# A change to a kernel

A Trainium2 kernel in raw Bass. Each change is traced through the code before it is run; then its result is given, and at the end why.

## The inputs

From the reference program:

~~~python
kernel_name = 'mk_flamingo_gated_d1_seqx_r4_28e059'
~~~

The reference program's inputs, by name, type and shape:

~~~text
x: float32 [16, 256, 512]
ctx_2048: float32 [16, 256, 512]
g_xattn: float32 [1]
g_ffn: float32 [1]
L0_xattn_time_decay: float32 [512]
L0_xattn_time_first: float32 [512]
L0_ffn_router: float32 [512, 8]
L0_ffn_w_up_gate: float32 [8, 512, 704]
L0_ffn_w_down: float32 [8, 352, 512]
L0_ffn_shared_w_up_gate: float32 [512, 2816]
L0_ffn_shared_w_down: float32 [1408, 512]
~~~

## The kernel

This version passes the check below. Parts that the changes do not touch are left out, as marked.

~~~python
from contextlib import ExitStack
import concourse.bass as bass
from concourse import mybir
F32, F16, U32 = mybir.dt.float32, mybir.dt.float16, mybir.dt.uint32
ALU, ACT, AX = mybir.AluOpType, mybir.ActivationFunctionType, mybir.AxisListType
P = 128
BATCH, STEPS, D = 16, 256, 512
KT = D // P
TILES = BATCH * STEPS // P
GT = 4
GROUPS = TILES // GT
NTOK = TILES * P
SEG = P + 1
E, TOPK, I, J = 8, 2, 352, 1408
# ... lines 15 to 19 left out
IM = [min(P, I - P * m) for m in range(IT)]
JT = J // P
EPS = 1e-5
WS = 2.0 ** 7
HS = 2.0 ** 4
TRASH = E * CAP
SLOTS = JT + GT
WCH = 2 * KT + IT
# ... lines 28 to 33 stand in the diff
    with es:
        def sb(name, shape, dt):
            return es.enter_context(nc.sbuf_tensor(name, shape, dt))
        def pb(name, shape):
            return es.enter_context(nc.psum_tensor(name, shape, F32))
        def sem(name):
            return es.enter_context(nc.semaphore(name))
        xln_d = nc.dram_tensor("xln_d", (NTOK, D), F32, kind="Internal").ap()
        slot_out_d = nc.dram_tensor("slot_out_d", (E * CAP, D), F32, kind="Internal").ap()
        slot_tok_d = nc.dram_tensor("slot_tok_d", (TRASH + TOPK * NTOK, 1), F32, kind="Internal").ap()
        acc = sb("acc", [P, TILES * D], F32)
        wreg = sb("wreg", [P, JT * 3 * 1024], F16)
        hreg = sb("hreg", [P, JT * 2 * 512], F16)
# ... lines 47 to 49 left out
        sU = wreg[:, 0:JT * 2048].rearrange("p (m g h k c) -> p m g h k c", m=JT, g=2, h=2, k=KT)
        sD = wreg[:, JT * 2048:JT * 3072].rearrange("p (j h c) -> p j h c", j=JT, h=2)
        hh = hreg[:, :].rearrange("p (j h t) -> p j h t", j=JT, h=2)
# ... lines 53 to 59 left out
        ctxb = [carve(D) for _ in range(2)]
        kbuf = carve(D)
        ek = carve(D)
        xln = [carve(D) for _ in range(2)]
        scan_in = carve(2 * KT * SEG).rearrange("p (n k s) -> p n k s", n=2, k=KT)
        scan_out = carve(2 * KT * SEG).rearrange("p (n k s) -> p n k s", n=2, k=KT)
        nd = carve(2 * D).rearrange("p (n k t) -> p n k t", n=2, k=KT)
# ... lines 67 to 73 left out
        wst = [carve(D) for _ in range(2)]
# ... lines 75 to 87 left out
        rowid = sb("rowid", [P, TILES], F32)
# ... lines 89 to 100 left out
        topv = sb("topv", [P, TILES * 2], F32)
        topi = sb("topi", [P, TILES * 2], F32)
        wcomb = sb("wcomb", [P, TOPK, TILES], F32)
        cslot = sb("cslot", [P, TILES * 2], U32)
# ... lines 105 to 117 left out
        valid = sb("valid", [P, 2, TILES], F32)
        wtmp = sb("wtmp", [P, 2, TILES], F32)
# ... lines 120 to 123 left out
        PT = pb("PT", [P, 512])
# ... lines 125 to 130 left out
        bn1 = sem("bn1"); var1 = sem("var1"); rstd1 = sem("rstd1")
        k_norm = sem("k_norm"); k_turned = sem("k_turned"); v_turned = sem("v_turned"); v_used = sem("v_used")
        ek_ready = sem("ek_ready"); k1_ready = sem("k1_ready"); k2_ready = sem("k2_ready")
        kv_steps = sem("kv_steps"); nd_ready = sem("nd_ready")
        carried = sem("carried"); scanned = sem("scanned"); summed = sem("summed")
        rcp_done = sem("rcp_done"); y_done = sem("y_done"); y_turned = sem("y_turned"); x2_done = sem("x2_done")
        bn2 = sem("bn2"); var2 = sem("var2"); rstd2 = sem("rstd2"); xln_ready = sem("xln_ready")
        xln_stored = [sem(f"xln_stored{r}") for r in range(2)]
        x_turned = sem("x_turned"); xhi_ready = sem("xhi_ready"); xlo_ready = sem("xlo_ready")
        logits_ready = sem("logits_ready"); logits_taken = sem("logits_taken"); top_steps = sem("top_steps")
        wu_in = [sem(f"wu_in{r}") for r in range(4)]
        wd_in = [sem(f"wd_in{r}") for r in range(3)]
        wu_hi = sem("wu_hi"); wu_lo = sem("wu_lo"); wd_hi = sem("wd_hi"); wd_sc = sem("wd_sc"); wd_lo = sem("wd_lo")
# ... lines 144 to 146 left out
        rsteps = sem("rsteps"); pos_ready = sem("pos_ready"); wsteps = sem("wsteps"); tr_steps = sem("tr_steps")
# ... lines 148 to 156 left out
        edown_ready = sem("edown_ready"); ostaged = sem("ostaged")
        ostored = [sem(f"ostored{r}") for r in range(2)]
        cidx_copied = sem("cidx_copied")
        crows = [sem(f"crows{r}") for r in range(4)]
        cfirst = sem("cfirst"); combined = sem("combined"); out_stored = sem("out_stored")
        def acc_tile(c):
            return acc[:, bass.ds(c * D, D)]
        block = es.enter_context(nc.Block())
# ... lines 165 to 174 stand in the diff
                sp.dma_start(acc_tile(c), x_rows[bass.ds(c * P, P), :]).then_inc(in_loaded[r], 16)
                sp.dma_start(ctxb[r], ctx_rows[bass.ds(c * P, P), :]).then_inc(in_loaded[r], 16)
            def attn_group(g, last=False):
                for k in range(GT):
                    c = GT * g + k
                    sp.wait_ge(v_turned, c + 1)
                    if not (last and k >= GT - 2):
                        load_tile(c + 2, k % 2)
                    sp.wait_ge(xln_ready, c + 1)
                    sp.dma_start(xln_d[bass.ds(c * P, P), :], xln[k % 2]).then_inc(xln_stored[k % 2], 16)
# ... lines 185 to 188 left out
            with sp.Fori(0, GROUPS - 1) as n:
                attn_group(n)
            attn_group(GROUPS - 1, last=True)
            sp.wait_ge(slots_sent, 16 * TOPK * TILES)
            sp.dma_start(tokt, slot_tok_d[0:E * CAP, :].rearrange("(a b) o -> a (b o)", b=P)).then_inc(slots_back, 16)
            def load_chunk(e, p, q):
                w = WCH * e + q
                r = (p + q) % 2
                if isinstance(e, int) and w < 2:
                    sp.wait_ge(xlo_ready, TILES)
# ... lines 199 to 212 left out
            with sp.Fori(1, E // 2) as i:
# ... lines 214 to 216 left out
            with sp.Fori(0, GROUPS) as n:
# ... lines 218 to 220 left out
            sp.wait_ge(out_stored, 16 * GROUPS)
            for r in range(2):
                sp.wait_ge(ostored[r], 16 * (E * EC + 1))
                sp.wait_ge(xln_stored[r], 16 * TILES // 2)
            sp.wait_ge(slots_sent, 16 * TOPK * TILES)
        @block.gpsimd
        def _(pool):
# ... lines 228 to 241 left out
            chain(pool.iota(rowid[:, :], pattern=[[P, TILES]], base=0, channel_multiplier=1,
# ... lines 243 to 250 left out
            def wait_alone(s, v):
                pool.wait_ge(s, v)
                pool.sem_inc(pool_waits, 1)
            def inv_std(n, done_v, done_r, c):
                pool.wait_ge(done_v, c + 1)
                pool.tensor_tensor(rstd[:, n:n + 1], ve[:, n:n + 1], mhalf[:, :], ALU.pow).then_inc(done_r, 1)
            def factors(c, k, first):
                ekv = ek.rearrange("p (k t) -> p k t", k=KT)
                pool.wait_ge(ek_ready, c + 1)
                if not (first and k == 0):
                    pool.wait_ge(scanned, c)
                pool.tensor_tensor(scan_in[:, 1, :, 1:SEG], ekv, e12[:, 0, :].unsqueeze(2).to_broadcast([P, KT, P]),
                                   ALU.mult).then_inc(k1_ready, 1)
                if not (first and k == 0):
                    pool.wait_ge(y_done, c)
                pool.tensor_tensor(nd[:, 1], ekv, e12[:, 1, :].unsqueeze(2).to_broadcast([P, KT, P]),
                                   ALU.mult).then_inc(k2_ready, 1)
            def add_states(c):
                pool.wait_ge(nd_ready, c + 1)
                pool.wait_ge(scanned, c + 1)
                pool.tensor_tensor(nd, nd, scan_out[:, :, :, 0:P], ALU.add).then_inc(summed, 1)
            def send_slots(g, t):
                for k in range(TOPK):
                    pool.indirect_dma_start(
                        out=slot_tok_d, out_offset=bass.IndirectOffsetOnAxis(ap=sidx[:, 2 * t + k:2 * t + k + 1], axis=0),
                        in_=stok[:, t:t + 1], in_offset=None).then_inc(slots_sent, 16)
# ... lines 277 to 303 stand in the diff
            pool.wait_ge(gidx_ready, 1)
            pool.wait_ge(hlo_ready, JT * (GROUPS - 1))
            for r in range(2):
                pool.wait_ge(xln_stored[r], 16 * TILES // 2)
            def gather_expert(e, p, first):
                pool.tensor_copy(eidx[:, p, :], gidx[:, bass.ds(ET * e, ET)]).then_inc(eidx_ready, 1)
                wait_alone(eidx_ready, e + 1)
                for s in range(ET):
# ... lines 312 to 318 left out
            with pool.Fori(1, E // 2) as i:
# ... lines 320 to 333 left out
            with pool.Fori(1, GROUPS) as n:
# ... lines 335 to 338 left out
        def _(act):
# ... lines 340 to 344 left out
            ug_v = s_ug.rearrange("(k p) (g m c) -> p g m k c", p=P, g=2, m=JT)
# ... lines 346 to 363 left out
            def split_down_hi(m):
# ... lines 365 to 368 left out
                if m >= 1 and m + 2 < JT:
                    act.wait_ge(wd_lo, m)
                    load_d(m + 2)
            def split_up_hi(m):
                act.wait_ge(wu_in[m % 4], 32 * (m // 4 + 1))
                act.activation(sU[:, m, :, 0], sst_u[:, m % 4], ACT.Copy, scale=WS).then_inc(wu_hi, 1)
                if m >= 1 and m + 3 < JT:
                    act.wait_ge(wu_lo, m)
                    load_u(m + 3)
# ... lines 378 to 384 stand in the diff
                act.wait_ge(x_turned, c + 1)
                act.activation(xT[:, par, 0, :, k * P:(k + 1) * P], PT[:, :].rearrange("p (k t) -> p k t", k=KT),
                               ACT.Copy).then_inc(xhi_ready, 1)
            def shared_hidden(g, gpar, m):
                n = JT * g + m
                r = (gpar + m) % 2
                act.wait_ge(up_ready, n + 1)
                if m >= 2:
                    act.wait_ge(hlo_ready, n - 1)
# ... lines 394 to 418 stand in the diff
                w = WCH * e + q
                r = (p + q) % 2
                act.wait_ge(ew_in[r], 16 * (WCH * half + (WCH * p + q) // 2 + 1))
                if q < 2 * KT:
                    act.activation(eU[p][:, q % 2, 0, q // 2], wst[r][:, 0:I], ACT.Copy, scale=WS).then_inc(ew_hi, 1)
                else:
                    j = q - 2 * KT
                    act.activation(eD[p][0:IM[j], j, 0], wst[r][0:IM[j], :], ACT.Copy, scale=WS).then_inc(ew_hi, 1)
            def gather_hi(e, p, j):
                cc = EC * e + j
                for t in range(2):
                    act.wait_ge(xg_turned, 2 * cc + t + 1)
                    if not (isinstance(e, int) and cc < 2):
                        act.wait_ge(eup_ready, IT * (cc - 1))
                    T = (PT, PR)[t]
                    act.activation(xgT[:, (p + j) % 2, 0, :, t * P:(t + 1) * P],
                                   T[:, :].rearrange("p (k t) -> p k t", k=KT), ACT.Copy).then_inc(xg_hi, 1)
            def expert_hidden(e, p, j, m):
# ... lines 437 to 441 left out
                if not (isinstance(e, int) and n < 2):
# ... lines 443 to 455 left out
            def expert(e, p, half, last=False):
                for j in range(EC):
                    for m in range(IT):
                        q = IT * j + m
                        if not last and q < WCH:
# ... lines 461 to 463 left out
                        elif not last:
# ... lines 465 to 467 left out
                    elif not last:
# ... lines 469 to 472 left out
            act.wait_ge(down_added, TILES - GT)
# ... lines 474 to 477 left out
            with act.Fori(0, E // 2 - 1) as i:
                expert(2 * i, 0, i)
                expert(2 * i + 1, 1, i)
            expert(E - 2, 0, E // 2 - 1)
            expert(E - 1, 1, E // 2 - 1, last=True)
            group(GROUPS - 1, None, 1)
        @block.tensor
        def _(pe):
            def turn(dst, src):
# ... lines 487 to 575 stand in the diff
            pe.wait_ge(rlo, 1)
# ... lines 577 to 587 stand in the diff
                    s = 2 * j + t
                    pe.wait_ge(gathered[t], 16 * cc + 16)
                    if not isinstance(e, int) or cc > 0:
                        pe.wait_ge(xg_lo, 2 * cc)
                    T = (PT, PR)[t]
                    for kt in range(KT):
                        mm = pe.transpose(T[:, kt * P:(kt + 1) * P], xg[s % 2][:, kt * P:(kt + 1) * P], ident[:, :])
                    mm.then_inc(xg_turned, 1)
            def up_chunk(e, p, j):
# ... lines 597 to 600 left out
                for m in range(IT):
# ... lines 602 to 604 left out
                    if not (isinstance(e, int) and n < 2):
# ... lines 606 to 626 left out
            def expert(e, p, last=False):
                for j in range(EC):
                    if j + 1 < EC:
                        up_chunk(e, p, j + 1)
                    elif not last:
# ... lines 632 to 634 left out
                    elif not last:
# ... lines 636 to 638 left out
            pe.wait_ge(rsteps, R_PER * GROUPS)
            pe.transpose(PR[:, 0:E * ET], tokt, ident[0:E * ET, 0:E * ET]).then_inc(slots_turned, 1)
            pe.wait_ge(gidx_ready, 1)
            pe.wait_ge(down_added, TILES - GT)
# ... lines 643 to 645 left out
            with pe.Fori(0, E // 2 - 1) as i:
# ... lines 647 to 649 left out
            expert(E - 1, 1, last=True)
            pe.wait_ge(ostaged, ET * E)
            pe.wait_ge(ehlo_ready, IT * EC * E)
            group(GROUPS - 1, None, 1)
        @block.vector
        def _(dve):
# ... lines 656 to 662 left out
            dve.tensor_scalar(e12[:, 0, :], PR[:, 0:KT], 0.0, -1.0, ALU.max, ALU.mult).then_inc(consts, 1)
# ... lines 664 to 668 left out
            tab_step(dve.tensor_scalar(gates[:, 0:1], gates[:, 3:4], 1.0 / (WS * HS), None, ALU.mult))
            dve.wait_ge(rhi, 1)
            dve.scalar_tensor_tensor(out=rt_w[:, 1], in0=rt_f[:, :, :], scalar=WS, in1=rt_w[:, 0],
                                     op0=ALU.mult, op1=ALU.subtract).then_inc(rlo, 1)
# ... lines 673 to 675 left out
            def wait_alone(s, v):
                dve.wait_ge(s, v)
                dve.sem_inc(dve_waits, 1)
# ... lines 679 to 684 left out
            def stage_a(g, k):
                wait_alone(in_loaded[k % 2], 32 * (2 * g + k // 2 + 1))
                stats(GT * g + k, 0, bn1, var1)
            def stage_b(c, k, first):
                dve.wait_ge(rstd1, c + 1)
                if not (first and k == 0):
                    dve.wait_ge(k_turned, c)
                dve.tensor_scalar(kbuf, acc_tile(c), mv[:, 0, 0:1], rstd[:, 0:1], ALU.subtract, ALU.mult).then_inc(k_norm, 1)
            def stage_g(c, k, first):
                start = k % 2 == 0
                v = PR[:, :].rearrange("p (k t) -> p k t", k=KT)
                if start:
                    dve.memset(scan_in[:, :, :, 0], 0.0).then_inc(carried, 1)
                else:
                    dve.wait_ge(scanned, c)
                    dve.tensor_copy(scan_in[:, :, :, 0], scan_out[:, :, :, P]).then_inc(carried, 1)
                dve.wait_ge(v_turned, c + 1)
                dve.wait_ge(k1_ready, c + 1)
                dve.tensor_tensor(scan_in[:, 0, :, 1:SEG], v, scan_in[:, 1, :, 1:SEG], ALU.mult).then_inc(kv_steps, 1)
                dve.wait_ge(k2_ready, c + 1)
                if not (first and k == 0):
                    dve.wait_ge(y_turned, c)
                dve.tensor_tensor(nd[:, 0], v, nd[:, 1], ALU.mult).then_inc(kv_steps, 1)
                dve.wait_ge(carried, c + 1)
                dve.wait_ge(kv_steps, 2 * c + 2)
                if not (first and k == 0):
                    dve.wait_ge(summed, c)
                if start:
                    dve.tensor_copy(nd[:, 0, :, 0], v[:, :, 0]).then_inc(v_used, 1)
                    dve.memset(nd[:, 1, :, 0], 1.0).then_inc(nd_ready, 1)
                else:
                    dve.sem_inc(v_used, 1)
                    dve.sem_inc(nd_ready, 1)
                for n in range(2):
                    ins = dve.tensor_tensor_scan(scan_out[:, n].rearrange("p k s -> p (k s)"),
                                                 decay.rearrange("p k s -> p (k s)"),
                                                 scan_in[:, n].rearrange("p k s -> p (k s)"), 0.0, ALU.mult, ALU.add)
# ... lines 722 to 730 stand in the diff
                                         op0=ALU.mult, op1=ALU.add).then_inc(x2_done, 1)
                wait_alone(x2_done, c + 1)
                stats(c, 1, bn2, var2)
            def stage_e(g, k, first):
                c = GT * g + k
                dve.wait_ge(rstd2, c + 1)
                if not (first and k < 2):
                    dve.wait_ge(xln_stored[k % 2], 16 * (2 * g + k // 2))
                    dve.wait_ge(x_turned, c - 1)
                dve.tensor_scalar(xln[k % 2], acc_tile(c), mv[:, 1, 0:1], rstd[:, 1:2],
                                  ALU.subtract, ALU.mult).then_inc(xln_ready, 1)
            def stage_f(c, k, par):
                dve.wait_ge(xhi_ready, c + 1)
                dve.tensor_tensor(xT[:, par, 1, :, k * P:(k + 1) * P], PT[:, :].rearrange("p (k t) -> p k t", k=KT),
                                  xT[:, par, 0, :, k * P:(k + 1) * P], ALU.subtract).then_inc(xlo_ready, 1)
            def stage_r(c):
                dve.wait_ge(logits_ready, c + 1)
                dve.tensor_reduce(lt[:, :], PR[:, 0:2 * E].rearrange("p (n e) -> p e n", n=2), AX.X, ALU.add).then_inc(logits_taken, 1)
                wait_alone(logits_taken, c + 1)
                dve.max(top8[:, :], lt[:, :]).then_inc(top_steps, 1)
                wait_alone(top_steps, 4 * c + 1)
                dve.max_index(top8i[:, :], top8[:, :], lt[:, :]).then_inc(top_steps, 1)
                dve.wait_ge(top_steps, 4 * c + 2)
                dve.tensor_copy(topv[:, bass.ds(2 * c, 2)], top8[:, 0:2]).then_inc(top_steps, 1)
                dve.tensor_copy(topi[:, bass.ds(2 * c, 2)], top8i[:, 0:2]).then_inc(top_steps, 1)
            def split_up_lo(m):
                dve.wait_ge(wu_hi, m + 1)
                dve.scalar_tensor_tensor(out=sU[:, m, :, 1], in0=sst_u[:, m % 4], scalar=WS, in1=sU[:, m, :, 0],
                                         op0=ALU.mult, op1=ALU.subtract).then_inc(wu_lo, 1)
            def shared_hidden(g, gpar, m):
                n = JT * g + m
                r = (gpar + m) % 2
# ... lines 763 to 768 stand in the diff
                n = GT * g + t
                dve.wait_ge(down_ready, n + 1)
                dve.scalar_tensor_tensor(out=acc_tile(n), in0=PD[t % 2][:, :], scalar=gates[:, 0:1], in1=acc_tile(n),
                                         op0=ALU.mult, op1=ALU.add).then_inc(down_added, 1)
            def step(g, n, ins):
                ins.then_inc(rsteps, 1)
                wait_alone(rsteps, R_PER * g + n)
            def route_choices(g):
                wait_alone(top_steps, 4 * GT * (g + 1))
                for k in range(TOPK):
                    step(g, 1 + k, dve.tensor_tensor(
                        oh[:, k], topi[:, bass.ds(2 * GT * g, 2 * GT)].rearrange("p (t n) -> p n t", n=2)[:, k].unsqueeze(2)
                        .to_broadcast([P, GT, E]), iotae[:, :].unsqueeze(1).to_broadcast([P, GT, E]), ALU.is_equal))
                step(g, 3, dve.tensor_tensor(ohs[:, :, :], oh[:, 0], oh[:, 1], ALU.add))
                dve.tensor_tensor(ohx[:, 1], ohx[:, 0], ohs[:, 0], ALU.add).then_inc(rsteps, 1)
                dve.wait_ge(rsteps, R_PER * g + 4)
                dve.tensor_tensor(ohx[:, 2], ohx[:, 1], ohs[:, 1], ALU.add).then_inc(rsteps, 1)
                dve.wait_ge(rsteps, R_PER * g + 5)
                dve.tensor_tensor(ohx[:, 3], ohx[:, 2], ohs[:, 2], ALU.add).then_inc(rsteps, 1)
                dve.wait_ge(rsteps, R_PER * g + 6)
            def route_slots(g, first):
                wait_alone(pos_ready, g + 1)
                step(g, 7, dve.tensor_copy(pos[:, :, :], PR[:, 0:GT * E].rearrange("p (t e) -> p t e", e=E)))
                step(g, 8, dve.tensor_tensor(ohx[:, 0], ohx[:, 3], ohs[:, 3], ALU.add))
                for k in range(TOPK):
                    step(g, 9 + k, dve.tensor_tensor(sprod[:, k], oh[:, k], pos[:, :, :], ALU.mult))
                step(g, 11, dve.tensor_reduce(posk[:, :, :], sprod[:, :, :, :], AX.X, ALU.add))
                vg = valid[:, :, bass.ds(GT * g, GT)]
                tg = topi[:, bass.ds(2 * GT * g, 2 * GT)].rearrange("p (t n) -> p n t", n=2)
                step(g, 12, dve.tensor_scalar(vg, posk[:, :, :], float(CAP), None, ALU.is_lt))
                step(g, 13, dve.tensor_scalar(posk[:, :, :], posk[:, :, :], float(CAP - 1), None, ALU.min))
                step(g, 14, dve.scalar_tensor_tensor(out=slot[:, :, :], in0=tg, scalar=float(CAP), in1=posk[:, :, :],
                                                     op0=ALU.mult, op1=ALU.add))
                step(g, 15, dve.tensor_copy(cslot[:, bass.ds(2 * GT * g, 2 * GT)].rearrange("p (t n) -> p n t", n=2),
                                            slot[:, :, :]))
                if not first:
                    wait_alone(slots_sent, 16 * TOPK * GT * g)
                step(g, 16, dve.tensor_copy(stok[:, :], rowid[:, bass.ds(GT * g, GT)]))
                for k in range(TOPK):
                    dve.tensor_scalar(trash[:, k], stok[:, :], float(TRASH + NTOK * k), None, ALU.add).then_inc(tr_steps, 1)
                wait_alone(tr_steps, 5 * g + 2)
                dve.tensor_tensor(slot[:, :, :], slot[:, :, :], trash[:, :, :], ALU.subtract).then_inc(tr_steps, 1)
                wait_alone(tr_steps, 5 * g + 3)
                dve.tensor_tensor(slot[:, :, :], slot[:, :, :], vg, ALU.mult).then_inc(tr_steps, 1)
                wait_alone(tr_steps, 5 * g + 4)
# ... lines 814 to 843 stand in the diff
                        if s < JT:
# ... lines 845 to 859 stand in the diff
                ins.then_inc(wsteps, 1)
                dve.wait_ge(wsteps, nw[0])
            tv = topv[:, :].rearrange("p (t n) -> p n t", n=2)
            wstep(dve.tensor_tensor(wtmp[:, 0], tv[:, 1], tv[:, 0], ALU.subtract))
            wstep(dve.tensor_scalar(wtmp[:, 0], wtmp[:, 0], 1.0 / WS, None, ALU.mult))
            dve.wait_ge(exps, 5)
            wstep(dve.tensor_scalar(wtmp[:, 0], wtmp[:, 1], 1.0, None, ALU.add))
            wstep(dve.reciprocal(wcomb[:, 0, :], wtmp[:, 0]))
            wstep(dve.tensor_tensor(wcomb[:, 1, :], wcomb[:, 0, :], wtmp[:, 1], ALU.mult))
            wstep(dve.scalar_tensor_tensor(out=wcomb[:, :, :], in0=wcomb[:, :, :], scalar=gates[:, 3:4],
                                           in1=valid[:, :, :], op0=ALU.mult, op1=ALU.mult))
            def weights_lo(e, p, q):
# ... lines 872 to 874 left out
                if q < 2 * KT:
                    dve.scalar_tensor_tensor(out=eU[p][:, q % 2, 1, q // 2], in0=wst[r][:, 0:I], scalar=WS,
                                             in1=eU[p][:, q % 2, 0, q // 2], op0=ALU.mult, op1=ALU.subtract).then_inc(ew_lo, 1)
                else:
                    j = q - 2 * KT
                    dve.scalar_tensor_tensor(out=eD[p][0:IM[j], j, 1], in0=wst[r][0:IM[j], :], scalar=WS,
                                             in1=eD[p][0:IM[j], j, 0], op0=ALU.mult, op1=ALU.subtract).then_inc(ew_lo, 1)
            def gather_lo(e, p, j):
                for t in range(2):
                    dve.wait_ge(xg_hi, 2 * (EC * e + j) + t + 1)
                    T = (PT, PR)[t]
# ... lines 886 to 888 left out
            def expert_hidden(e, p, j, m):
# ... lines 890 to 893 left out
                dve.scalar_tensor_tensor(out=esr[r][0:M, :], in0=PU[r][1][0:M, 0:CH], scalar=HS / WS,
                                         in1=esr[r][0:M, :], op0=ALU.mult, op1=ALU.mult).then_inc(eh_ready, 1)
# ... lines 896 to 898 left out
            def expert(e, p, last=False):
                for j in range(EC):
                    for m in range(IT):
                        q = IT * j + m
                        if not last and q < WCH:
# ... lines 904 to 906 left out
                        elif not last:
# ... lines 908 to 910 left out
                    elif not last:
# ... lines 912 to 920 left out
            with dve.Fori(0, E // 2 - 1) as i:
# ... lines 922 to 924 left out
            expert(E - 1, 1, last=True)
            def combine(n, t):
                c = GT * n + t
                dve.wait_ge(crows[t], 32 * (n + 1))
                dve.scalar_tensor_tensor(out=acc_tile(c), in0=cg[t][:, 0, :], scalar=wcomb[:, 0, bass.ds(c, 1)],
                                         in1=acc_tile(c), op0=ALU.mult, op1=ALU.add).then_inc(cfirst, 1)
                dve.wait_ge(cfirst, c + 1)
# ... lines 932 to 937 stand in the diff
                    shared_hidden(GROUPS - 1, 1, s)
                else:
                    add_down(GROUPS - 1, s - JT)
            for t in range(GT):
                combine(GROUPS - 1, t)
_INS = ["x", "ctx_2048", "g_xattn", "g_ffn", "L0_xattn_time_decay", "L0_xattn_time_first", "L0_ffn_router",
        "L0_ffn_w_up_gate", "L0_ffn_w_down", "L0_ffn_shared_w_up_gate", "L0_ffn_shared_w_down"]
def kernel(**inputs):
# ... lines 946 to 950 left out
    for name in _INS:
        a = np.ascontiguousarray(inputs[name])
        arrays[f"in_{name}"] = a
        args.append(nc.dram_tensor(f"in_{name}", a.shape, mybir.dt.from_np(a.dtype), kind="ExternalInput").ap())
    args.append(nc.dram_tensor("out_0", (BATCH, STEPS, D), F32, kind="ExternalOutput").ap())
    build(nc, *args)
    return run(nc, [arrays], core_ids=[0]).results[0]["out_0"]
~~~

## The check

Each version is built for the chip and then run in the instruction-level simulator with its race detector on. The run must end, and the outputs must be finite and agree with the reference within bounds. A version can fail by a data race, a semaphore race, a deadlock, NaN or inf, wrong values, a read of memory that it has not written, or a refusal by the build. The simulator fills memory that was never written with NaN and refuses most reads of bytes that still belong to an earlier tile. The race detector takes semaphore waits and drains, with what follows from them, as order. Queue order serves between TensorE's matmuls and transposes, except in the row-tile case below; on another engine it does not order a compute instruction's write after an earlier compute instruction's read, whatever the distance. It also counts as data races, when nothing orders them, two engines on one PSUM bank and 32-partition quadrant, reads included; two matmuls from different row tiles of one tiling mode into one bank and quadrant; and two Pool instructions in which different Q7 cores both read or both write the same 16 partitions, the cores being counted from each operand's start partition. A wait on an engine's compute instruction covers its earlier compute instructions. Most reads of SBUF or PSUM bytes last written under another tensor's name are refused, padding included.

## Change 1, to the kernel above

~~~diff
--- before.py
+++ after.py
@@ -28,6 +28,7 @@
 TABS = 6
 SPLIT_FIRST = 6
 PMADE = 9
+MID, LATE = 14, 18
 R_PREF, R_PER = 6, 17
 def build(nc, x, ctx_in, g_x, g_f, t_decay, t_first, router, w_ug, w_dn, s_ug, s_dn, out):
     es = ExitStack()
@@ -165,10 +166,13 @@
         x_rows, ctx_rows, out_rows = (t.rearrange("b t d -> (b t) d") for t in (x, ctx_in, out))
         def ups_at(gs, step):
             if gs is None:
-                return [step // 2] if step % 2 == 0 and step // 2 < SPLIT_FIRST else []
+                return [step // 2] if step >= 0 and step % 2 == 0 and step // 2 < SPLIT_FIRST else []
             return [step + SPLIT_FIRST] if isinstance(gs, int) and gs == 0 and step + SPLIT_FIRST < JT else []
-        def tiles_at(first, step):
-            return [k for k in range(GT) if first + 3 * k == step]
+        def tiles_at(stage, step, last=False):
+            return ([k for k in range(GT) if 3 * (k - 1) + stage == step] +
+                    [GT + k for k in range(2) if SLOTS + 3 * (k - 1) + stage == step and not last])
+        def steps_of(first):
+            return range(-5 if first else 0, SLOTS)
         @block.sync
         def _(sp):
             def load_tile(c, r):
@@ -277,27 +281,30 @@
             def split_down_lo(m):
                 pool.wait_ge(wd_hi, m + 1)
                 pool.tensor_tensor(sD[:, m, 1], sst_d[:, m % 3], sD[:, m, 0], ALU.subtract).then_inc(wd_lo, 1)
-            def attn_group(g, first=False, route=True):
-                for s in range(SLOTS):
-                    for k in tiles_at(3, s):
+            def attn_group(g, first=False, last=False):
+                for s in steps_of(first):
+                    for k in tiles_at(-2, s, last):
+                        inv_std(0, var1, rstd1, GT * g + k)
+                    for k in tiles_at(4, s):
                         inv_std(1, var2, rstd2, GT * g + k)
-                    for k in tiles_at(0, s):
-                        inv_std(0, var1, rstd1, GT * g + k)
-                    for k in tiles_at(1, s):
+                    for k in tiles_at(0, s, last):
                         factors(GT * g + k, k, first)
+                    for k in tiles_at(2, s, last):
                         add_states(GT * g + k)
-                    if first and s < JT:
+                    if first and 0 <= s < JT:
                         split_down_lo(s)
-                    if route:
-                        for t in tiles_at(5, s):
-                            if t == 0:
-                                wait_alone(rsteps, R_PER * g)
-                            send_slots(g - 1, t)
-            attn_group(0, first=True, route=False)
+                    if not first and s >= SLOTS - 2:
+                        if s == SLOTS - 2:
+                            wait_alone(rsteps, R_PER * g)
+                        for t in range(2):
+                            send_slots(g - 1, 2 * (s - SLOTS + 2) + t)
+            attn_group(0, first=True)
             attn_group(1)
-            with pool.Fori(1, GROUPS // 2) as n:
+            with pool.Fori(1, GROUPS // 2 - 1) as n:
                 attn_group(2 * n)
                 attn_group(2 * n + 1)
+            attn_group(GROUPS - 2)
+            attn_group(GROUPS - 1, last=True)
             pool.wait_ge(rsteps, R_PER * GROUPS)
             for t in range(GT):
                 send_slots(GROUPS - 1, t)
@@ -378,7 +385,7 @@
             def exp_k(c, k, first):
                 act.wait_ge(k_turned, c + 1)
                 if not (first and k == 0):
-                    act.wait_ge(y_done, c)
+                    act.wait_ge(k2_ready, c)
                 act.activation(ek, PT[:, :], ACT.Exp).then_inc(ek_ready, 1)
             def x_hi(g, k, first, par):
                 c = GT * g + k
@@ -394,25 +401,27 @@
                 act.activation(srng[:, r, :], PU[r][0][:, :], ACT.Silu, scale=1.0 / WS).then_inc(silu_done, 1)
                 act.wait_ge(h_ready, n + 1)
                 act.activation(hh[:, m, 0, :], srng[:, r, :], ACT.Copy).then_inc(hhi_ready, 1)
-            def group(gs, ga, gpar, first=False):
-                for s in range(SLOTS):
+            def group(gs, ga, gpar, first=False, last=False):
+                for s in steps_of(first):
                     if ga is not None:
-                        for k in tiles_at(1, s):
+                        for k in tiles_at(6, s):
+                            x_hi(ga, k, first, 1 - gpar)
+                        for k in tiles_at(0, s, last):
                             exp_k(GT * ga + k, k, first)
-                        for k in tiles_at(5, s):
-                            x_hi(ga, k, first, 1 - gpar)
                     for m in ups_at(gs, s):
                         split_up_hi(m)
                     if gs is None:
-                        if s < JT:
+                        if 0 <= s < JT:
                             split_down_hi(s)
                     elif s < JT:
                         shared_hidden(gs, gpar, s)
             group(None, 0, 1, first=True)
             group(0, 1, 0)
-            with act.Fori(0, GROUPS // 2 - 1) as n:
+            with act.Fori(0, GROUPS // 2 - 2) as n:
                 group(2 * n + 1, 2 * n + 2, 1)
                 group(2 * n + 2, 2 * n + 3, 0)
+            group(GROUPS - 3, GROUPS - 2, 1)
+            group(GROUPS - 2, GROUPS - 1, 0, last=True)
             act.wait_ge(wsteps, 2)
             act.activation(wtmp[:, 1], wtmp[:, 0], ACT.Exp).then_inc(exps, 1)
             def weights_hi(e, p, q, half):
@@ -487,89 +496,109 @@
                 for kt in range(KT):
                     mm = pe.transpose(dst[:, kt * P:(kt + 1) * P], src[:, kt * P:(kt + 1) * P], ident[:, :])
                 return mm
-            def turn_kv(g, k, first, route):
-                c = GT * g + k
+            def turn_k(c, k, first):
                 pe.wait_ge(k_norm, c + 1)
-                if not (first and k == 0):
-                    pe.wait_ge(x2_done, c)
+                if k == 1:
+                    pe.wait_ge(ek_ready, c)
+                elif not (first and k == 0):
+                    pe.wait_ge(xlo_ready, c if k == GT else c - 1)
                 turn(PT, kbuf).then_inc(k_turned, 1)
-                if k == 1 and route:
-                    pe.wait_ge(rsteps, R_PER * (g - 1) + R_PREF + 1)
-                if not (first and k < 2):
-                    pe.wait_ge(logits_taken, c if k == 0 else c - 1)
+            def turn_v(c, k, first):
+                if k == 1:
+                    pe.wait_ge(v_used, c)
+                elif not (first and k == 0):
+                    pe.wait_ge(logits_taken, c if k == GT else c - 1)
                 turn(PR, ctxb[k % 2]).then_inc(v_turned, 1)
-            def turn_y(c):
+            def turn_y(c, k):
                 pe.wait_ge(y_done, c + 1)
-                if not (isinstance(c, int) and c == 0):
+                if k < GT - 1:
+                    pe.wait_ge(ek_ready, c + 2)
+                else:
                     pe.wait_ge(xlo_ready, c)
                 turn(PT, nd[:, 0].rearrange("p k t -> p (k t)")).then_inc(y_turned, 1)
             def turn_x(c, k):
                 pe.wait_ge(xln_ready, c + 1)
+                turn(PT, xln[k % 2]).then_inc(x_turned, 1)
+            def logits(g, k, par, route):
+                c = GT * g + k
+                pe.wait_ge(xlo_ready, c + 1)
                 if k < GT - 1:
-                    pe.wait_ge(ek_ready, c + 2)
-                turn(PT, xln[k % 2]).then_inc(x_turned, 1)
-            def logits(c, k, par):
-                pe.wait_ge(xlo_ready, c + 1)
-                pe.wait_ge(v_used, c + 2 if k < GT - 1 else c + 1)
+                    pe.wait_ge(v_used, c + 2)
+                elif route:
+                    pe.wait_ge(rsteps, R_PER * (g - 1) + R_PREF + 1)
+                else:
+                    pe.wait_ge(logits_taken, c)
                 for hl in range(2):
                     for kt in range(KT):
                         mm = pe.matmul(PR[:, 0:2 * E], xT[:, par, hl, kt, k * P:(k + 1) * P], rt_w[:, :, kt, :],
                                        start=(hl == 0 and kt == 0), stop=(hl == 1 and kt == KT - 1))
                 mm.then_inc(logits_ready, 1)
-            def positions(g, turned):
+            def positions(g, taken):
                 pe.wait_ge(rsteps, R_PER * g + R_PREF)
-                if turned is not None:
-                    pe.wait_ge(v_used, turned)
+                pe.wait_ge(logits_taken, taken)
                 pe.matmul(PR[:, 0:GT * E], pref[:, 0, :], ohs[:, :, :], start=True, stop=False)
                 pe.matmul(PR[:, 0:GT * E], pref[:, 1, :], ohx[:, 0:GT, :], start=False, stop=True).then_inc(pos_ready, 1)
-            def up_pair(g, gpar, m, split):
+            def up_pair(g, gpar, m, split, turns):
                 n = JT * g + m
                 r = (gpar + m) % 2
                 if split:
                     pe.wait_ge(wu_lo, m + 1)
                 if m >= 2:
                     pe.wait_ge(h_ready, n - 1)
+                done = 0
                 for gu in range(2):
                     for kt in range(KT):
                         for a, b in ((0, 0), (0, 1), (1, 0)):
+                            for turned in turns.get(done, ()):
+                                turned()
                             mm = pe.matmul(PU[r][gu][:, :], sU[:, m, gu, a, kt, :], xT[:, gpar, b, kt, :],
                                            start=(kt == 0 and a + b == 0), stop=(kt == KT - 1 and a == 1))
+                            done += 1
                 mm.then_inc(up_ready, 1)
-            def down_tile(g, t):
+            def down_tile(g, t, turns):
                 n = GT * g + t
                 if t >= 2:
                     pe.wait_ge(down_added, n - 1)
+                done = 0
                 for j in range(JT):
                     if t == 0:
                         pe.wait_ge(hlo_ready, JT * g + j + 1)
                     for a, b in ((0, 0), (0, 1), (1, 0)):
+                        for turned in turns.get(done, ()):
+                            turned()
                         mm = pe.matmul(PD[t % 2][:, :], hh[:, j, a, t * P:(t + 1) * P], sD[:, j, b, :],
                                        start=(j == 0 and a + b == 0), stop=(j == JT - 1 and a == 1))
+                        done += 1
                 mm.then_inc(down_ready, 1)
-            def group(gs, ga, gpar, first=False, split=False):
+            def group(gs, ga, gpar, first=False, split=False, last=False):
                 if gs is not None:
                     pe.wait_ge(xlo_ready, GT * gs + GT)
-                for s in range(SLOTS):
+                for s in steps_of(first):
+                    turns = {0: [], MID: [], LATE: []}
                     if ga is not None:
-                        for k in tiles_at(3, s):
-                            turn_y(GT * ga + k)
-                        for k in tiles_at(1, s):
-                            turn_kv(ga, k, first, not first)
-                        for k in tiles_at(5, s):
-                            turn_x(GT * ga + k, k)
                         for k in tiles_at(6, s):
-                            logits(GT * ga + k, k, 1 - gpar)
-                        if s == 2 and not first:
-                            positions(ga - 1, GT * ga + 1)
-                    if gs is not None:
-                        if s < JT:
-                            up_pair(gs, gpar, s, split)
-                        else:
-                            if split and s == JT:
-                                pe.wait_ge(wd_lo, JT)
-                            down_tile(gs, s - JT)
-                if ga is not None:
-                    logits(GT * ga + GT - 1, GT - 1, 1 - gpar)
+                            turns[0].append(lambda k=k: turn_x(GT * ga + k, k))
+                        for k in tiles_at(7, s):
+                            turns[0].append(lambda k=k: logits(ga, k, 1 - gpar, not first))
+                        for k in tiles_at(2, s, last):
+                            turns[0].append(lambda k=k: turn_v(GT * ga + k, k, first))
+                        for k in tiles_at(4, s):
+                            turns[MID].append(lambda k=k: turn_y(GT * ga + k, k))
+                        for k in tiles_at(0, s, last):
+                            turns[LATE].append(lambda k=k: turn_k(GT * ga + k, k, first))
+                        if s == SLOTS - 3 and not first:
+                            turns[0].append(lambda: positions(ga - 1, GT * ga + 3))
+                        if s == SLOTS - 1 and last:
+                            turns[LATE].append(lambda: positions(ga, TILES))
+                    if gs is None:
+                        for turned in turns[0] + turns[MID] + turns[LATE]:
+                            turned()
+                    elif s < JT:
+                        up_pair(gs, gpar, s, split, turns)
+                    else:
+                        if split and s == JT:
+                            pe.wait_ge(wd_lo, JT)
+                        down_tile(gs, s - JT, turns)
             pe.wait_ge(pmade, PMADE)
             pe.wait_ge(tab_in, 32)
             pe.transpose(PR[:, 0:2 * KT], tab_rows, ident[0:2 * KT, 0:2 * KT]).then_inc(tab_turned, 1)
@@ -577,11 +606,11 @@
             pe.wait_ge(tabs, TABS)
             group(None, 0, 1, first=True)
             group(0, 1, 0, split=True)
-            with pe.Fori(0, GROUPS // 2 - 1) as n:
+            with pe.Fori(0, GROUPS // 2 - 2) as n:
                 group(2 * n + 1, 2 * n + 2, 1)
                 group(2 * n + 2, 2 * n + 3, 0)
-            pe.wait_ge(logits_taken, TILES)
-            positions(GROUPS - 1, None)
+            group(GROUPS - 3, GROUPS - 2, 1)
+            group(GROUPS - 2, GROUPS - 1, 0, last=True)
             def turn_slots(e, p, j):
                 cc = EC * e + j
                 for t in range(2):
@@ -722,9 +751,9 @@
                 ins.then_inc(scanned, 1)
             def stage_d(c):
                 wait_alone(summed, c + 1)
-                dve.reciprocal(ek, nd[:, 1].rearrange("p k t -> p (k t)")).then_inc(rcp_done, 1)
+                dve.reciprocal(nd[:, 1], nd[:, 1]).then_inc(rcp_done, 1)
                 dve.wait_ge(rcp_done, c + 1)
-                dve.tensor_tensor(nd[:, 0], nd[:, 0], ek.rearrange("p (k t) -> p k t", k=KT), ALU.mult).then_inc(y_done, 1)
+                dve.tensor_tensor(nd[:, 0], nd[:, 0], nd[:, 1], ALU.mult).then_inc(y_done, 1)
             def stage_x(c):
                 dve.wait_ge(y_turned, c + 1)
                 dve.scalar_tensor_tensor(out=acc_tile(c), in0=PT[:, :], scalar=gates[:, 2:3], in1=acc_tile(c),
@@ -763,6 +792,9 @@
                 dve.wait_ge(silu_done, n + 1)
                 dve.scalar_tensor_tensor(out=srng[:, r, :], in0=PU[r][1][:, :], scalar=HS / WS, in1=srng[:, r, :],
                                          op0=ALU.mult, op1=ALU.mult).then_inc(h_ready, 1)
+            def shared_hidden_lo(g, gpar, m):
+                n = JT * g + m
+                r = (gpar + m) % 2
                 dve.wait_ge(hhi_ready, n + 1)
                 dve.tensor_tensor(hh[:, m, 1, :], srng[:, r, :], hh[:, m, 0, :], ALU.subtract).then_inc(hlo_ready, 1)
             def add_down(g, t):
@@ -814,30 +846,34 @@
                 dve.tensor_tensor(slot[:, :, :], slot[:, :, :], trash[:, :, :], ALU.add).then_inc(tr_steps, 1)
                 wait_alone(tr_steps, 5 * g + 5)
                 step(g, 17, dve.tensor_copy(sidx[:, :].rearrange("p (t n) -> p n t", n=2), slot[:, :, :]))
-            def group(gs, ga, gpar, first=False):
+            def group(gs, ga, gpar, first=False, last=False):
                 par = 1 - gpar
-                for s in range(SLOTS):
-                    if ga is not None:
-                        for k in tiles_at(3, s):
-                            stage_x(GT * ga + k)
-                        for k in tiles_at(0, s):
-                            stage_a(ga, k)
-                        for k in tiles_at(4, s):
-                            stage_e(ga, k, first)
-                        for k in tiles_at(5, s):
-                            stage_f(GT * ga + k, k, par)
-                        for k in tiles_at(6, s):
-                            stage_r(GT * ga + k)
-                        for k in tiles_at(0, s):
-                            stage_b(GT * ga + k, k, first)
-                        for k in tiles_at(1, s):
-                            stage_g(GT * ga + k, k, first)
-                        for k in tiles_at(2, s):
-                            stage_d(GT * ga + k)
-                        if s == 0 and not first:
-                            route_choices(ga - 1)
-                        if s == 3 and not first:
-                            route_slots(ga - 1, isinstance(ga, int) and ga == 1)
+                for s in steps_of(first):
+                    for k in tiles_at(7, s):
+                        stage_r(GT * ga + k)
+                    for k in tiles_at(6, s):
+                        stage_f(GT * ga + k, k, par)
+                    for k in tiles_at(5, s):
+                        stage_e(ga, k, first)
+                    if gs is not None and 1 <= s <= JT:
+                        shared_hidden_lo(gs, gpar, s - 1)
+                    for k in tiles_at(3, s, last):
+                        stage_d(GT * ga + k)
+                    for k in tiles_at(-2, s, last):
+                        stage_a(ga, k)
+                    for k in tiles_at(4, s):
+                        stage_x(GT * ga + k)
+                    for k in tiles_at(-2, s, last):
+                        stage_b(GT * ga + k, k, first)
+                    for k in tiles_at(2, s, last):
+                        stage_g(GT * ga + k, k, first)
+                    if s == SLOTS - 4 and not first:
+                        route_choices(ga - 1)
+                    if s == SLOTS - 3 and not first:
+                        route_slots(ga - 1, isinstance(ga, int) and ga == 1)
+                    if s == SLOTS - 1 and last:
+                        route_choices(ga)
+                        route_slots(ga, False)
                     for m in ups_at(gs, s):
                         split_up_lo(m)
                     if gs is not None:
@@ -845,15 +881,13 @@
                             shared_hidden(gs, gpar, s)
                         else:
                             add_down(gs, s - JT)
-                if ga is not None:
-                    stage_r(GT * ga + GT - 1)
             group(None, 0, 1, first=True)
             group(0, 1, 0)
-            with dve.Fori(0, GROUPS // 2 - 1) as n:
+            with dve.Fori(0, GROUPS // 2 - 2) as n:
                 group(2 * n + 1, 2 * n + 2, 1)
                 group(2 * n + 2, 2 * n + 3, 0)
-            route_choices(GROUPS - 1)
-            route_slots(GROUPS - 1, False)
+            group(GROUPS - 3, GROUPS - 2, 1)
+            group(GROUPS - 2, GROUPS - 1, 0, last=True)
             nw = [0]
             def wstep(ins):
                 nw[0] += 1
@@ -932,6 +966,8 @@
                 dve.scalar_tensor_tensor(out=acc_tile(c), in0=cg[t][:, 1, :], scalar=wcomb[:, 1, bass.ds(c, 1)],
                                          in1=acc_tile(c), op0=ALU.mult, op1=ALU.add).then_inc(combined, 1)
             for s in range(SLOTS):
+                if 1 <= s <= JT:
+                    shared_hidden_lo(GROUPS - 1, 1, s - 1)
                 for c in range(2 * s, min(2 * s + 2, TILES - GT)):
                     combine(c // GT, c % GT)
                 if s < JT:
~~~

### Trace

1. The diff, in order.
- `MID, LATE = 14, 18` are matmul indices.
- `tiles_at` and `steps_of` set a new schedule in which tiles 4 and 5 stand for the next group's tiles 0 and 1. The first group begins at step -5.
- Pool `attn_group`: new order of `inv_std`, `factors`, `add_states`; `send_slots` moves to steps 13 and 14.
- ACT: `exp_k` waits `k2_ready` instead of `y_done`; `x_hi` comes before `exp_k`; the loop is shortened and two groups are peeled off.
- PE: `turn_kv` is split into `turn_k` (PT) and `turn_v` (PR); the waits of `turn_y`, `turn_x`, `logits` and `positions` change; turns are issued between matmuls.
- DVE: `stage_d` uses `nd[:, 1]` in place of `ek`; `shared_hidden_lo` is split off; stages are reordered; routing moves to steps 11, 12 and 14.
- The final DVE loop gains `shared_hidden_lo`.

2. Schedule. JT=11, SLOTS=15, TILES=32, GROUPS=8. Stage bases 3(k-1) are -3, 0, 3, 6, with tile 4 at 12 and tile 5 at 15. Is any stage lost or doubled at a group border? Stage -2 falls at -5, -2, 1, 4 and, for the next group, at 10 and 13; those equal -5 and -2 minus the border. Stage 0 of tile 5 is step 15, out of range, so it runs as tile 1 at step 0. Stage 2 of tile 4 is 14; of tile 5, 17, so step 2 next time. Stage 3 of tile 4 is 15, so step 0 as tile 0. Stage 7 of tile 3 is 13. Each stage therefore runs once per tile. `last` suppresses the tiles that do not exist.

3. Loop trips. ACT, PE and DVE: `Fori(0, 2)` gives ga=2..5, then (5,6) and (6,7). Pool: `Fori(1, 3)` gives 2..5, then 6 and 7. The parities alternate 1, 0 throughout.

4. PT order on PE, X before Y before K within a step: K0(-3), K1(0), Y0(1), X0(3), K2(3), Y1(4), X1(6), K3(6), Y2(7), X2(9), Y3(10), X3(12), K4(12). Does each overwrite wait for the reader before it?
- K1: `ek_ready, c` covers exp of K0.
- K2 and K3: `xlo_ready, c - 1` covers X0 and X1, `stage_f` included.
- K4: `xlo_ready, c` covers X3.
- Y0..Y2: `ek_ready, c + 2` covers K of the next tile. Y3: `xlo_ready, c` covers X2.
- X: `xln_ready, c + 1` comes after `stage_x` has read PT.
Every pair has its wait.

5. PR order: V0(-1), V1(2), L0(4), V2(5), L1(7), V3(8), L2(10), positions(12), L3(13), V4(14).
- V1 waits `v_used, c`; V2 and V3 wait `logits_taken, c - 1` for L0 and L1; V4 waits `logits_taken, c` for L3.
- L0..L2 wait `v_used, c + 2`.
- Positions waits `4*ga+3`, which is L2 taken. L3 waits rsteps 17(g-1)+7, the copy out of PR; in the first group it waits `logits_taken, c`.
- The last positions waits 32, which is L3 of tile 31.
The bank never has two users unordered.

6. Turns inside accumulations. `up_pair` has 24 matmuls and `down_tile` 33, so indices 14 and 18 are always reached. Do the transposes disturb the open group? The Trainium skill's PSUM page confines a first matmul's clearing to its own 2 KiB bank; the turns write PT or PR, while the open sums are in PU or PD. `lambda k=k` fixes k, and the other captured names are constant while the lambda runs.

7. Deadlock, step by step. K2 at LATE of step 3 waits for `stage_f(0)` of step 3: DVE reaches it needing `xhi_ready`, which ACT gives first in step 3 from X0 at the front of PE's step. Y at MID needs `y_done` from the preceding step. `stage_x` then waits for that Y, before `shared_hidden` at the end of the step. Pool's `inv_std(0)` precedes `inv_std(1)`, and DVE runs `stage_a`, `stage_x`, `stage_b`: `stage_x` needs no rstd1, so nothing closes a ring.

8. Steps 11 to 14. `down_tile(0)` waits up to `hlo_ready` 11 of the group; DVE gives it at s=11, before `add_down`. Step 12: X3, then positions, which needs `route_choices` from DVE step 11; K4 needs `stage_f(3)`, before `route_slots`. Step 13: L3 needs step 7 of the routing, done in 12. Last group, step 14: positions at index 18 needs rsteps 17*7+6 from `route_choices(7)`, before `add_down(6,3)`. `route_slots(7)` waits slots_sent 16*2*4*7=896; Pool sends group 6 at steps 13 and 14 after rsteps 119, set at DVE step 12. It ends.

9. Slot buffers. Can `sidx` or `stok` be overwritten during a send? `wait_alone(slots_sent, 16 * TOPK * GT * g)` stands before both writes, and the sends of group g come only after rsteps 17(g+1). Closed for the first trip too, where nothing has been sent.

10. `ek` and `nd`. Exp of tile c overwrites `ek`: its readers are now only the two Pool multiplies of tile c-1, and `k2_ready, c` covers both. `reciprocal(nd[:, 1], nd[:, 1])` is followed by a wait on `rcp_done`; SBUF operands, same shape. Pool's next write of `nd[:, 1]` waits `y_done, c`, after the multiply that reads it. `nd[:, 0]` is rewritten after `y_turned, c`. `scan_in` is guarded by `scanned, c`.

11. `stage_a` before `stage_b` of the same tile, three steps after the last `stage_b`: is `mv[:, 0]` rewritten while tile c-1 reads it? In the first group `stage_b(0)` is at -5 and `stage_a(1)` at -2 with only a load wait between. The body of `stats` is left out; it takes `bn1` and `var1`, but its waits are not printed. Pool's write of `rstd` waits `var1, c + 1`, later on DVE than `stage_b(c-1)`. The old code had the same pair with hardly more between. No fault is shown.

12. `kbuf`: `k_turned, c`. `xln`: `xln_stored` 16*(2g+k//2) and `x_turned, c - 1`. `ctxb`: turn_v follows turn_k, whose k_norm follows `in_loaded`; SP reloads after `v_turned`. Load of tile 4 is issued after V2 and xln of tile 1 (step 5), needed at step 10. `in_loaded` with k=4 gives 32*(2g+3), the count of tile 0 of the next group.

13. `srng` and `hh` after the split. ACT's silu of m waits `hlo_ready, n - 1`, index m-2, which DVE does at step m-1. For m=0 and 1 the up_ready follows PE's wait for all eleven `hlo_ready`. The final loop has lo at s=1..11. `xT`: x_hi now begins at step 3, but `x_turned` covers PE's reads of that parity in the previous group. How the staging buffers are carved is left out.

14. Weighing: no fault is met. The riskiest new access is K4 into PT inside `down_tile(1)`, closed by `pe.wait_ge(xlo_ready, c if k == GT else c - 1)`. The remaining doubt lies in `stats` and the carved aliases, which are not printed. The forecast is that the version passes.

Verdict before the run: it passes the check (chance of passing: 82 in 100).

### Result

The version passed the check.

## Why change 1 passed

A near version deadlocked:

~~~text
DeadlockException: Deadlock detected!
simulate(): machine quiescent with 8 timeline(s) still parked — deadlock:
  Core 0: ACT waits for PE, PE waits for DVE, DVE waits for ACT.
  The program has branches, so an instruction said to be still to come may never run.
  Core 0: ACT is stuck at I-1491 (EventSemaphore, just before kernel.py:389): k_turned (Sem117) is 5 and must be >= 6. PE I-3313 (Matmult, kernel.py:497) would add 1, but comes 4 instructions after I-3309, where PE is stuck; 18 more instructions would add to it.
[cut]
~~~

From that version to this one:

~~~diff
--- before.py
+++ after.py
@@ -171,5 +171,5 @@
         def tiles_at(stage, step, last=False):
             return ([k for k in range(GT) if 3 * (k - 1) + stage == step] +
-                    [GT for _ in range(1) if SLOTS - 3 + stage == step and not last])
+                    [GT + k for k in range(2) if SLOTS + 3 * (k - 1) + stage == step and not last])
         def steps_of(first):
             return range(-5 if first else 0, SLOTS)
~~~

The change starts the first two tiles of a group up to five steps before that group, so the work must be handed over at group borders. With `SLOTS` 15 and `GT` 4, stage -2 of tile 1 (`stage_a`, `inv_std`, `stage_b`) falls at step -2. Only the first group has that step, because `steps_of` gives every other group 0 to 14. The line that makes up for this is `[GT + k for k in range(2) if SLOTS + 3 * (k - 1) + stage == step and not last]`. Its k=0 yields tile 4 at 10, and its k=1 yields tile 5 at 15-2 = 13. Stage 0 of tile 5 is 15, so it runs as tile 1 at step 0 of the next group.

The near version's `[GT for _ in range(1) ...]` hands over tile 4 alone. Group 1 still calls `exp_k` and `turn_k` for tile 5 at step 0, but its `stage_b` was never issued. The message fits: ACT needs `k_turned` 6, which is tile 5, and has 5. PE is stuck four instructions before the transpose that would add it, likely at `pe.wait_ge(k_norm, c + 1)`. DVE waits for ACT, likely on `wu_hi` in `split_up_lo(6)`, which comes before `shared_hidden` at step 0 of `group(0, 1, 0)`, since ACT reaches `split_up_hi(6)` only after `exp_k`. The rule comes from the code: every wait's increment must be issued.

On a chip. No chip run of this version is shown, and a pass in the simulator leaves that open.

The trace in hindsight. The forecast was right. Step 2 decided it: "Stage -2 falls at -5, -2, 1, 4 and, for the next group, at 10 and 13" recounts correctly, and 13 is the entry the near version lacked.
Step 11 is false twice. "hardly more between": the old code ran `stage_g(0)`, `stage_d(0)` and `stage_x(0)` between `stage_b(0)` and `stage_a(1)`; now the first group runs none of them there. "three steps after the last": from tile 3 (step 4) to tile 4 (step 10) it is six.
Step 10's "guarded by `scanned, c`" omits the even-tile `memset`, which has no such wait; `summed` in `stage_d` of the preceding tile orders it.
Steps 11 and 13 left `stats` and the carving open as unprinted; the pass settles both for the checker.

To carry over. When a software pipeline is shifted across a group border, list for each stage the step of every tile handed over and check that each tile's stage is issued exactly once, in the group before or after, before trusting the waits that count it.
